# A change to a kernel

A Trainium2 kernel in raw Bass. Each change is traced through the code before it is run; then its result is given, and at the end why.

## The inputs

From the reference program:

~~~python
kernel_name = 'mk_seq_postln_d2_jaxref_r8_ea76f7'
~~~

The reference program's inputs, by name, type and shape:

~~~text
L0_attn_inputs: float32 [4, 512, 128]
L0_attn_ln_gamma: float32 [128]
L0_attn_ln_beta: float32 [128]
L0_attn_Wq: float32 [16, 16]
L0_attn_bq: float32 [16]
L0_attn_Wk: float32 [16, 16]
L0_attn_bk: float32 [16]
L0_attn_Wv: float32 [16, 16]
L0_attn_bv: float32 [16]
L0_attn_Wp: float32 [16, 16]
L0_attn_u_bias: float32 [8, 16]
L0_attn_v_bias: float32 [8, 16]
L0_attn_Wo: float32 [128, 128]
L0_attn_bo: float32 [128]
L0_ffn_rms_w: float32 [128]
L0_ffn_gate_w: float32 [8, 128]
L0_ffn_W1: float32 [8, 128, 512]
L0_ffn_b1: float32 [8, 512]
L0_ffn_W2: float32 [8, 512, 128]
L0_ffn_b2: float32 [8, 128]
L1_attn_W_in: float32 [128, 512]
L1_attn_b_in: float32 [512]
L1_attn_conv_w: float32 [256, 1, 3]
L1_attn_conv_b: float32 [256]
L1_attn_Wa: float32 [256, 256]
L1_attn_ba: float32 [256]
L1_attn_Wb: float32 [256, 256]
L1_attn_bb: float32 [256]
L1_attn_Wc: float32 [256, 256]
L1_attn_bc: float32 [256]
L1_attn_Wo: float32 [256, 128]
L1_attn_bo: float32 [128]
L1_attn_gamma: float32 [128]
L1_attn_beta: float32 [128]
L1_ffn_router_w: float32 [128, 14]
L1_ffn_w1: float32 [14, 128, 256]
L1_ffn_b1: float32 [14, 256]
L1_ffn_w2: float32 [14, 256, 128]
L1_ffn_b2: float32 [14, 128]
~~~

## The kernel

This version passes the check below. Parts that the changes do not touch are left out, as marked.

~~~python
from contextlib import ExitStack
import numpy as np
import concourse.bass as bass
from concourse import mybir
from concourse.alu_op_type import AluOpType as ALU
F32 = mybir.dt.float32
I32 = mybir.dt.int32
U32 = mybir.dt.uint32
ACT = mybir.ActivationFunctionType
AX = mybir.AxisListType
P = 128
B, S, D = 4, 512, 128
TB = S // P
NTOK = B * TB
H, DH = 8, 16
HG = 4
NG = H // HG
# ... lines 18 to 24 left out
HP = 32
STEPS = B * NG * 2 * TB
# ... lines 27 to 37 left out
    at, out = 0, {}
# ... lines 39 to 59 left out
def plan_attention():
    jobs, plan = [], []
    def put(event):
        if event[0] == "job":
            jobs.append(event[1:])
            plan.append(("job", len(jobs) - 1))
        else:
            plan.append(event)
    per = NG * 2 * TB
    later = {}
    def at(step, *events):
        later.setdefault(step, []).extend(events)
# ... lines 72 to 84 left out
    for b in range(1, B):
        base = per * (b - 1)
        first = 3 if b == 1 else 0
        at(base if b == 1 else base - 1, ("stats", b))
        at(base + first, ("normz", b))
        at(base + first + 1, ("job", "zT", b))
        at(base + first + 2, ("job", "k", b, 0), ("kb", b, 0))
        at(base + first + 3, ("job", "k", b, 1), ("kb", b, 1))
        at(base + 7, ("job", "t1", b, 0))
        at(base + 8, ("job", "t2", b, 0), ("q", b, 0))
        at(base + 9, ("job", "corr", b))
        at(base + 10, ("job", "t1", b, 1))
        at(base + 11, ("job", "t2", b, 1), ("q", b, 1))
        at(base + 13, ("job", "v", b), ("xbo", b))
    for m in range(1, B * NG):
        for i in range(TB):
            at(8 * m + 2 * i - 6, ("delta", m, i))
    for b in range(B):
        base = per * b
# ... lines 104 to 110 stand in the diff
        at(base + 23, ("post2", b))
        at(base + 24, ("rms", b))
# ... lines 113 to 123 stand in the diff
        if TB <= s < STEPS - TB:
# ... lines 125 to 134 stand in the diff
        for e in later.pop(s, []):
            put(e)
# ... lines 137 to 146 stand in the diff
    return [
        ("mean", 1), ("sum", 0), ("sum", 1), ("z", 0), ("turn", 0), ("in", 0), ("sum", 2), ("z", 1), ("sg", 0), ("turn", 1),
        ("conv", 0), ("sc", 0), ("in", 1), ("u", 0), ("sg", 1), ("z", 2), ("conv", 1), ("gate", 0, 0), ("turn", 2),
        ("sc", 1), ("u", 1), ("sum", 3), ("scan", 0, 0), ("gate", 0, 1), ("z", 3), ("scan", 0, 1), ("gate", 1, 0),
        ("in", 2), ("sg", 2), ("conv", 2), ("scan", 1, 0), ("out", 0), ("sc", 2), ("u", 2), ("turn", 3), ("gate", 1, 1),
        ("router", 0), ("scan", 1, 1), ("in", 3), ("sg", 3), ("x3", 0), ("conv", 3), ("gate", 2, 0), ("logits", 0),
        ("sc", 3), ("u", 3), ("scale", 0), ("scan", 2, 0), ("out", 1), ("rank", 0), ("weigh", 0), ("gate", 2, 1), ("scan", 2, 1),
        ("scatter", 0), ("x3", 1), ("router", 1), ("gate", 3, 0), ("logits", 1), ("scale", 1), ("scan", 3, 0), ("out", 2),
        ("rank", 1), ("weigh", 1), ("gate", 3, 1), ("x3", 2), ("scan", 3, 1), ("scatter", 1), ("router", 2), ("logits", 2),
        ("scale", 2), ("out", 3), ("rank", 2), ("weigh", 2), ("router", 3), ("x3", 3), ("scatter", 2), ("logits", 3), ("scale", 3),
        ("rank", 3), ("weigh", 3), ("scatter", 3)]
def build(nc, x_in, ca_in, ct_in, cb_in, wp0_in, wp1_in, out):
    jobs, plan = plan_attention()
    number = {j: k for k, j in enumerate(jobs)}
    power = {e: k + 1 for k, e in enumerate(e for e in plan if e[0] in ("stats", "post", "rms"))}
# ... lines 162 to 174 left out
    with ExitStack() as ctx:
        def sb(name, shape, dt=F32):
            return ctx.enter_context(nc.sbuf_tensor(name, shape, dt))
        def sem(name):
            return ctx.enter_context(nc.semaphore(name))
        banks = ctx.enter_context(nc.psum_tensor("banks", [P, 8, 512], F32))
        bank = [banks[:, i, :] for i in range(8)]
        ca = sb("ca", [P, WIDE_A])
        cb = sb("cb", [P, WIDE_B])
        def A(name, rows=slice(None)):
            at, w = COL_A[name]
            return ca[rows, at:at + w]
        def C(name, a=0, n=None, rows=slice(None)):
            at, w = COL_B[name]
            return cb[rows, at + a:at + a + (w - a if n is None else n)]
# ... lines 190 to 194 left out
        at = WIDE_T
# ... lines 196 to 218 left out
        xbw = sb("xb", [P, NTOK, DW1])
        xcw = sb("xc", [P, NTOK, DW])
        xb, xc = xbw[:, :, 0:D], xcw[:, :, 0:D]
# ... lines 222 to 229 left out
        cxT = att[:, beside + 2 * S:beside + 3 * S]
# ... lines 231 to 257 left out
        mv = sb("mv", [P, 2, TB, 2])
        rstd = sb("rstd", [P, 4, TB])
        dev = sb("dev", [P, 2, TB])
# ... lines 261 to 263 left out
        half = sb("half", [P, NTOK])
# ... lines 265 to 271 left out
        own_flat, upto_flat, run = (sb(n, [P, E1 * each]) for n in ("own", "upto_tile", "run"))
# ... lines 273 to 295 left out
        s_ct = [sem(f"s_ct{g}") for g in range(NG)]
# ... lines 297 to 306 left out
        s_x1 = sem("s_x1")
        s_xn2 = sem("s_xn2")
        s_xbo = sem("s_xbo")
        s_set = sem("s_set")
        s_pow = sem("s_pow")
        s_gstep = sem("s_gstep")
        s_v = sem("s_v")
# ... lines 314 to 322 left out
        s_job = sem("s_job")
        s_outd = sem("s_outd")
# ... lines 325 to 386 left out
        DA, PT, CTX, JOB = bank[4], bank[5], bank[6], bank[7]
        NHALF = STEPS // TB
        def place_of_step(s):
            m, u = divmod(s, 2 * TB)
            return m // NG, m % NG, s // TB, u // 2, 2 * (u % 2)
        early = {"pem": PT, "wqT": bank[4], "bias": PT, "zT": JOB, "fold": CTX, "k": bank[2], "t1a": bank[0], "t2a": bank[1],
                 "corr": JOB, "t1r": bank[3], "t2r": CTX}
        n_early = len(early)
        job_bank = [early[j[0]] if k < n_early else JOB for k, j in enumerate(jobs)]
# ... lines 396 to 408 stand in the diff
            return range(TB) if len(a) == 1 else range(a[1] * TB // 2, (a[1] + 1) * TB // 2)
        def parts(b, half_of=()):
            return b + 1 + (half_of[0] if half_of else 0)
        def queries(name):
            return slice(AHEAD if name[2:] == "r" else 0, AHEAD if name[2:] == "a" else S)
        def after(name, *where):
            return done[number[(name, *where)]]
        block = ctx.enter_context(nc.Block())
        @block.sync
        def _(eng):
# ... lines 419 to 421 left out
            for g in range(NG):
                mine = slice(g * WIDE_T // NG, (g + 1) * WIDE_T // NG)
# ... lines 424 to 427 left out
            for l, E in ((0, E0), (1, E1)):
                for k in range(E + 1):
                    eng.dma_start(xs[l][k * REGION:(k + 1) * REGION, :].rearrange("(t p) d -> p t d", p=P),
                                  zeros[:, 0:(DW, DW1)[l]].unsqueeze(1).broadcast_to([P, NTOK, (DW, DW1)[l]])).then_inc(s_zs[l], 16)
# ... lines 432 to 450 left out
            eng.wait_ge(*after("rank", B - 1, 1))
# ... lines 452 to 464 left out
        def _(eng):
            eng.memset(half[:, :], -0.5).then_inc(s_set, 1)
# ... lines 467 to 474 left out
            steps = [0]
            def rsqrt(var, dst, width, scale, eps, need):
                eng.wait_ge(*need)
                if steps[0]:
                    eng.wait_ge(s_gstep, steps[0])
                eng.tensor_scalar(dst, var, scale, eps, ALU.mult, ALU.add).then_inc(s_gstep, 1)
                steps[0] += 1
                eng.wait_ge(s_gstep, steps[0])
                eng.tensor_tensor(dst, dst, half[:, 0:width], ALU.pow).then_inc(s_pow, 1)
            def scatter(l, b, rows_from, *half_of):
# ... lines 485 to 492 left out
            for e in plan:
# ... lines 494 to 498 left out
                elif kind == "kd":
                    g = b
                    eng.wait_ge(s_ct[g], 16)
                    eng.tensor_tensor(T(f"kb{g}"), T(f"kb{g}"), T(f"ka{g}"), ALU.subtract).then_inc(s_kd, 1)
                elif kind == "normz" and b:
                    eng.wait_ge(s_job, number[("zT", b - 1)] + 1)
                    eng.wait_ge(s_pow, power[("stats", b)])
                    for t in range(TB):
                        eng.tensor_scalar(z[:, t, :], xa[:, b * TB + t, :], mv[:, 0, t, 0:1], rstd[:, 0, t:t + 1],
                                          ALU.subtract, ALU.mult).then_inc(s_z, 1)
                elif kind == "xbo":
# ... lines 510 to 514 left out
                    eng.tensor_tensor(xb[:, b * TB:(b + 1) * TB, :], xa[:, b * TB:(b + 1) * TB, :],
                                      A("bo").unsqueeze(1).broadcast_to([P, TB, D]), ALU.add).then_inc(s_xbo, 1)
                elif kind == "kb" and e[1:] != (0, 0):
                    g = e[2]
                    eng.wait_ge(*after("k", b, g))
                    if b >= 2:
                        eng.wait_ge(s_score, (b - 1) * NG * 2 * TB)
                    eng.wait_ge(s_kd, NG)
                    eng.tensor_tensor(kb[:, b % 2, g, :], ka[:, b % 2, g, :], T(f"kb{g}"), ALU.add).then_inc(s_kb, 1)
                elif kind == "q" and b:
# ... lines 525 to 527 left out
                    if b >= 2:
                        eng.wait_ge(s_score, (b - 1) * NG * 2 * TB)
# ... lines 530 to 536 left out
                elif kind == "delta":
                    m, i = e[1], e[2]
                    b, g = divmod(m, NG)
                    eng.wait_ge(*after("corr", b))
                    if m:
                        eng.wait_ge(s_fixed, 8 * (m - 1) + 2 * i + 2)
                    eng.tensor_tensor(delta[:, i, :, :], A("ident").unsqueeze(1).broadcast_to([P, HG, P]),
                                      corr[:, b % 2, i, g * HG:(g + 1) * HG].unsqueeze(2).broadcast_to([P, HG, P]),
                                      ALU.mult).then_inc(s_delta, 1)
                elif kind == "post" and b == B - 1:
                    i = slice(tiles_of(e[1:])[0], tiles_of(e[1:])[-1] + 1)
# ... lines 548 to 569 stand in the diff
                        eng.wait_ge(s_pow, power[("rms", b - 1)])
                    eng.tensor_scalar(dev[:, 0, :], mv[:, 1, :, 1], 1.0, 1e-5, ALU.mult, ALU.add).then_inc(s_gstep, 1)
                    eng.tensor_scalar(dev[:, 1, :], mv[:, 1, :, 1], 1.0 + 1e-6, 1e-11, ALU.mult, ALU.add)\
                       .then_inc(s_gstep, 1)
                    steps[0] += 2
                    eng.wait_ge(s_gstep, steps[0])
                    eng.tensor_tensor(rstd[:, 1:3, :], dev[:, :, :],
                                      half[:, 0:2 * TB].rearrange("p (k t) -> p k t", k=2), ALU.pow).then_inc(s_pow, 1)
                elif kind == "rms":
                    eng.wait_ge(s_pow, power[("post", b)])
                    eng.tensor_tensor(rstd[:, 3, :], dev[:, 0, :], rstd[:, 1, :], ALU.mult).then_inc(s_gstep, 1)
                    steps[0] += 1
                    eng.wait_ge(s_gstep, steps[0])
                    eng.tensor_tensor(rstd[:, 3, :], rstd[:, 3, :], rstd[:, 2, :], ALU.mult).then_inc(s_pow, 1)
                elif kind == "post2" and b < B - 1:
                    eng.wait_ge(s_pow, power[("post", b)])
                    for t in range(TB):
                        eng.tensor_scalar(xb[:, b * TB + t, :], xb[:, b * TB + t, :], mv[:, 1, t, 0:1],
                                          rstd[:, 1, t:t + 1], ALU.subtract, ALU.mult).then_inc(s_x1, 1)
# ... lines 589 to 606 left out
            def both_deviations(b):
                tiles = slice(b * TB, (b + 1) * TB)
                eng.wait_ge(s_var, nvar + place_of[(0, "sum", b)])
                eng.wait_ge(s_gstep, steps[0])
                eng.tensor_scalar(rstda[:, 0, tiles], mva[:, 0, tiles, 1], 0.25, 0.25e-5, ALU.mult, ALU.add)\
                   .then_inc(s_gstep, 1)
                eng.tensor_scalar(rstda[:, 1, tiles], mva[:, 0, tiles, 1], 1.0 + 1e-5, 1e-10, ALU.mult, ALU.add)\
                   .then_inc(s_gstep, 1)
                steps[0] += 2
                eng.wait_ge(s_gstep, steps[0])
                eng.tensor_tensor(rstda[:, :, tiles], rstda[:, :, tiles],
                                  half[:, 0:2 * TB].rearrange("p (k t) -> p k t", k=2), ALU.pow).then_inc(s_pow, 1)
# ... lines 619 to 643 left out
        def _(eng):
            for kind, *w in plan:
                if kind == "exp":
# ... lines 647 to 651 left out
                    eng.activation(prob[:, r, :], bank[r], ACT.Exp, bias=nmax[:, s % 2, jj:jj + 1]).then_inc(s_exp, 1)
# ... lines 653 to 660 left out
                elif kind == "ctx":
# ... lines 662 to 664 left out
                    if m:
                        eng.wait_ge(s_job, number[("ctxT", m - 1)] + 1)
                    eng.activation(cxr[:, i], CTX[:, i], ACT.Copy).then_inc(s_cx, 1)
                elif kind == "job" and acts(jobs[w[0]]):
# ... lines 669 to 671 left out
                    eng.wait_ge(s_job, k + 1)
# ... lines 673 to 678 left out
                    elif name == "zT":
                        if b:
                            eng.wait_ge(s_job, number[("t2", b - 1, NG - 1)] + 1)
# ... lines 682 to 684 left out
                    elif name == "xT":
                        eng.wait_ge(s_job, number[("logits", b - 1)] + 1)
                        eng.activation(xnT2[:, i], job_bank[k][:, i], ACT.Copy).then_inc(s_outa, 1)
                    else:
                        if b:
                            eng.wait_ge(s_job, number[("out", b - 1)] + 1)
                        eng.activation(cxT[:, i], job_bank[k][:, i], ACT.Copy).then_inc(s_outa, 1)
# ... lines 692 to 707 left out
            eng.activation(few[:, 0:1], half[:, 0:1], ACT.Sigmoid).then_inc(s_outa, 1)
            for kind, b, *half_of in middle:
                r = b % 2
                if kind == "mean":
                    eng.wait_ge(s_mean, 1)
                    eng.activation(rw[:, :], bank[7][:, 0:E1], ACT.Copy).then_inc(s_rw, 1)
                elif kind == "turn":
# ... lines 715 to 718 left out
                    eng.activation(xns[r], bank[6], ACT.Identity, bias=R("beta1"), scale=R("gamma1")).then_inc(s_copied, 1)
                elif kind == "in":
                    eng.wait_ge(s_cwb, NC)
                    for c in range(NC):
# ... lines 723 to 725 left out
                        eng.activation(pj[:, r, c, :], bank[c], ACT.Identity, bias=R("bin", c, 1)).then_inc(s_rpe, 1)
# ... lines 727 to 739 left out
                elif kind == "gate":
                    c = half_of[0]
                    for q, (dst, f, bias) in enumerate(((gb, ACT.Sigmoid, "bb"), (ga, ACT.Sigmoid, "ba"),
# ... lines 743 to 747 left out
                        eng.activation(dst[:, r, c, :], bank[4 + v % 2], f, bias=R(bias, c, 1)).then_inc(s_ract, 1)
# ... lines 749 to 755 left out
                elif kind == "router":
                    eng.wait_ge(s_turn, turn[(kind, b)])
                    if b:
                        eng.wait_ge(s_turn, turn[("logits", b - 1)])
                    eng.activation(xnT2[:, :], bank[6], ACT.Copy).then_inc(s_copied, 1)
            def turned(m):
# ... lines 762 to 764 left out
                eng.activation(xTs[:, m % RING, :], bank[6][:, 0:P], ACT.Copy).then_inc(s_xTs[1], 1)
# ... lines 766 to 789 left out
        def _(eng):
# ... lines 791 to 795 left out
            def warm(n, into):
                for _ in range(n):
                    eng.matmul(into, ident, ca[:, 0:into.shape[-1]], start=True, stop=True)
            def ranks(l, b, into, *half_of):
                E = (E0, E1)[l]
                i0, n = tiles_of((b, *half_of))[0], len(tiles_of((b, *half_of)))
                into_te = into[:, 0:n * E].rearrange("p (t e) -> p t e", t=n)
                eng.wait_ge(s_pick[l], parts(b, half_of))
                eng.matmul(into_te, C("upper"), own_[:, 0:E, i0 + 1:i0 + n + 1].rearrange("p e t -> p t e"),
                           start=True, stop=False)
                mm = eng.matmul(into_te, C("ones"), upto_tile[:, 0:E, i0:i0 + n].rearrange("p e t -> p t e"),
                                start=False, stop=True)
                if b == B - 1 and i0 + n == TB:
# ... lines 809 to 816 stand in the diff
                    b, g, _, i, j0 = place_of_step(s)
                    r = b % 2
                    if s >= 2:
                        eng.wait_ge(s_exp, 2 * (s - 2) + 2)
                    else:
                        for name in (("t1a", "t2a"), ("k", "t1r"))[s]:
                            eng.wait_ge(*after(name, 0, 0))
                    if s:
                        eng.wait_ge(s_diag, s)
                    if i == 0 and j0 == 0:
                        eng.wait_ge(*(s_q, NG * (b - 1) + g + 1) if b else (s_q0, 1 + 2 * g))
                        eng.wait_ge(s_kb, NG * b + g + 1)
                    if s == 2:
                        eng.wait_ge(s_q0, 2)
                    mine, split = slice(i * P, (i + 1) * P), i * P
                    def diagonal(jj):
                        rows = slice(HP * (j0 + jj), HP * (j0 + jj + 1))
                        return eng.matmul(DA[:, jj * P:(jj + 1) * P], qa[rows, r, g, mine], ka[rows, r, g, mine],
                                          start=True, stop=True)
                    def before(jj):
                        rows = slice(HP * (j0 + jj), HP * (j0 + jj + 1))
# ... lines 838 to 840 left out
                    def behind(jj):
                        rows = slice(HP * (j0 + jj), HP * (j0 + jj + 1))
# ... lines 843 to 878 left out
                elif kind == "tile":
                    i = w[0]
                    v, b, g = STEPS // TB - 1, B - 1, NG - 1
                    eng.wait_ge(s_pTs, 2 * (STEPS - TB) + 4 * (i - 1))
                    eng.wait_ge(s_cx, B * NG)
                    for t in range(TB):
                        for j in range(HG):
                            h = g * HG + j
                            mm = eng.matmul(CTX[HP * j:HP * (j + 1), i * P:(i + 1) * P], vv[:, b % 2, t, h * HP:(h + 1) * HP],
                                            probT[:, v % 2, j, t, i % 2 * P:(i % 2 + 1) * P],
                                            start=(t == 0), stop=(t == TB - 1))
                    mm.then_inc(s_pv, TB // 2)
                elif kind == "job":
# ... lines 892 to 898 stand in the diff
                    if jobs[k] in late:
                        eng.wait_ge(s_exp, 2 * STEPS)
                    used[at_bank] = k
                    if name == "pem":
                        mm = eng.matmul(bk[:, 0:H], A("wp"), A("pem"), start=True, stop=True)
                    elif name == "wqT":
                        mm = eng.transpose(bk[:, 0:P], A("wq"), ident)
                    elif name == "wo":
                        eng.wait_ge(s_cols, 6)
                        for g in range(NG):
                            mm = eng.matmul(bk[g * HG * DH:(g + 1) * HG * DH, 0:P], sel, A(f"wo{g}"), start=True, stop=True)
                    elif name == "fold":
                        eng.wait_ge(*after("wqT", 0))
                        for n, m in enumerate(("m1_0", "m2_0", "m1_1", "m2_1")):
                            mm = eng.matmul(bk[:, n * P:(n + 1) * P], wqT, A(m), start=True, stop=True)
# ... lines 914 to 942 left out
                    elif name == "corr":
# ... lines 944 to 946 left out
                        for t in range(TB):
                            mm = eng.matmul(bk[:, t * H:(t + 1) * H], xnT[:, t * P + 1:(t + 1) * P + 1],
                                            few[:, 4:4 + H], start=True, stop=True)
                    elif name == "ctxT":
                        eng.wait_ge(s_cx, parts(a[0], a[1:]))
                        for t in tiles_of(a):
                            mm = eng.transpose(bk[:, t * P:(t + 1) * P], cxr[:, t * P:(t + 1) * P], ident)
                    elif name == "cxT":
                        eng.wait_ge(*after("ctxT", NG * a[0] + NG - 1, *a[1:]))
                        for t in tiles_of(a):
                            mm = eng.transpose(bk[:, t * P:(t + 1) * P], cxq[:, t, :], ident)
                    elif name == "out":
                        eng.wait_ge(*after("cxT", *a))
                        eng.wait_ge(*after("wo", 0))
                        for t in tiles_of(a):
# ... lines 962 to 968 stand in the diff
                        eng.wait_ge(*after("xT", *a))
                        eng.wait_ge(s_cb, 16)
                        for n, t in enumerate(tiles_of(a)):
                            mm = eng.matmul(bk[:, n * E0:(n + 1) * E0], xnT2[:, t * P:(t + 1) * P], C("gate"),
                                            start=True, stop=True)
                    elif name == "rank":
                        mm = ranks(0, a[0], bk, *a[1:])
# ... lines 976 to 984 stand in the diff
                    eng.wait_ge(s_xload[l][m % LOADS], (m // LOADS + 1) * 16)
                    if m:
                        eng.wait_ge(s_xTs[l], m)
                    eng.transpose(bank[6][:, 0:P], xt[:, m, 0:D], ident).then_inc(s_xT[l], 1)
                def hidden(m, r, first):
                    eng.wait_ge(s_xTs[l], m + 1)
                    eng.wait_ge(s_wb[l], m + 1)
                    if not first:
                        eng.wait_ge(s_act[l], (m - (RING - 1)) * CH)
                    for c in range(CH):
                        mm = eng.matmul(bank[r][:, c * P:(c + 1) * P], wbuf[:, r, c * P:(c + 1) * P], xTs[:, r, :],
# ... lines 996 to 1015 left out
            for kind, b, *half_of in middle:
# ... lines 1017 to 1019 left out
                if kind == "mean":
                    eng.wait_ge(s_cr, 16)
                    eng.wait_ge(s_cen, 1)
                    eng.matmul(bank[7][:, 0:E1], cen[:, :], R("router"), start=True, stop=True).then_inc(s_mean, 1)
# ... lines 1024 to 1028 left out
                elif kind == "in":
                    eng.wait_ge(s_copied, copied[("turn", b)])
                    eng.wait_ge(s_cr, 16)
                    for c in range(2 * NC):
# ... lines 1033 to 1036 left out
                        eng.matmul(bank[c], R("win", c * P, P), xns[r], start=True, stop=True).then_inc(s_rp, 1)
# ... lines 1038 to 1072 left out
                elif kind == "rank":
                    eng.wait_ge(s_took, took[("logits", b)])
                    ranks(1, b, bank[6]).then_inc(s_turn, 1)
            experts(1, NT1, F1)
        @block.vector
        def _(eng):
            last = [None]
            tally = {}
            def count(s):
                tally[s.name] = tally.get(s.name, 0) + 1
                last[0] = (s, tally[s.name])
                return s
            def own():
                eng.wait_ge(*last[0])
            eng.memset(work[:, 0:2 * P], 1.0).then_inc(count(s_warm), 1)
            def stats(rows, half_, sem_out, tiles=range(TB)):
                own()
                for t in tiles:
                    eng.bn_stats(st[:, t, :], rows(t)).then_inc(count(s_v), 1)
                own()
                for t in tiles:
                    eng.bn_aggr(mv[:, half_, t, :], st[:, t, :]).then_inc(count(sem_out if t == tiles[-1] else s_v), 1)
# ... lines 1095 to 1099 left out
            def choose(l, b, logits, freed, *half_of):
# ... lines 1101 to 1109 left out
                if b == 0:
                    eng.memset(mine[:, :, 0:1], 0.0).then_inc(count(s_v), 1)
                eng.tensor_reduce(top, by_tile(logits, E), AX.X, ALU.max).then_inc(count(s_v), 1)
# ... lines 1113 to 1116 left out
                eng.scalar_tensor_tensor(out=chosen, in0=part, scalar=0.0, in1=K(f"rev{l}", 0, N),
                                         op0=ALU.is_ge, op1=ALU.mult).then_inc(count(s_v), 1)
                own()
                eng.tensor_reduce(best, by_tile(chosen, E), AX.X, ALU.max).then_inc(count(s_v), 1)
                own()
                eng.tensor_tensor(mine[:, :, i.start + 1:i.stop + 1].rearrange("p e t -> p t e"), by_tile(chosen, E),
                                  over_e(best, E), ALU.is_equal).then_inc(count(s_v), 1)
# ... lines 1124 to 1128 left out
            def put_in_place(l, b, found, freed, *half_of):
# ... lines 1130 to 1138 left out
                eng.tensor_reduce(place, by_tile(chosen, E), AX.X, ALU.add).then_inc(count(s_v), 1)
# ... lines 1140 to 1142 left out
                if b < B - 1:
                    eng.tensor_copy(own_[:, 0:E, 0:1], upto_tile[:, 0:E, TB:TB + 1]).then_inc(count(s_v), 1)
            def tabulate(l, totals, nt, width):
# ... lines 1146 to 1155 left out
                eng.tensor_tensor(over, totals.unsqueeze(2).broadcast_to([1, E, NTOK]),
                                  K(f"thr{l}", rows=first).rearrange("p (e i) -> p e i", e=E), ALU.is_gt)\
                   .then_inc(count(s_v), 1)
                own()
                eng.tensor_reduce(ntile, over, AX.X, ALU.add).then_inc(count(s_v), 1)
                own()
                eng.tensor_tensor_scan(upto, C("ones", 0, E, rows=first), ntile, 0.0, ALU.mult, ALU.add)\
                   .then_inc(count(s_v), 1)
                own()
                eng.tensor_tensor(slots, upto.unsqueeze(1).broadcast_to([1, nt, E]), number_of, ALU.is_le)\
                   .then_inc(count(s_v), 1)
                own()
                eng.tensor_reduce(tex, slots, AX.X, ALU.add).then_inc(count(s_v), 1)
                eng.tensor_tensor(held, slots, ntile.unsqueeze(1).broadcast_to([1, nt, E]), ALU.mult)\
                   .then_inc(count(s_v), 1)
# ... lines 1171 to 1173 left out
                eng.tensor_scalar(region, tex, float(-REGION), float(E * REGION), ALU.mult, ALU.add).then_inc(count(s_v), 1)
                eng.tensor_reduce(before, held, AX.X, ALU.add).then_inc(count(s_v), 1)
                own()
                eng.tensor_tensor(rest, number_of[:, :, 0], before, ALU.subtract).then_inc(count(s_v), 1)
# ... lines 1178 to 1180 left out
            def gates(l, E):
                own()
                eng.wait_ge(s_rte, l + 1)
                eng.tensor_reduce(total, lg[:, 0:NTOK * E].rearrange("p (i e) -> p i e", e=E), AX.X, ALU.add)\
                   .then_inc(count(s_v), 1)
                own()
                eng.reciprocal(sm[:, 4, :], total).then_inc(count(s_v), 1)
                own()
            for kind, *w in plan:
                if kind == "cols":
# ... lines 1191 to 1198 left out
                    eng.tensor_copy(colB, col[:, 0:1].broadcast_to([P, P])).then_inc(count(s_cols), 1)
# ... lines 1200 to 1205 left out
                elif kind in ("qa", "qr"):
# ... lines 1207 to 1209 left out
                    eng.tensor_tensor(qa[:, 0, 0, part], t1[:, part], t2[:, part], ALU.add).then_inc(count(s_v), 1)
                    own()
                    eng.wait_ge(s_set, 4)
                    eng.tensor_scalar(t3[:, ready], qa[:, 0, 0, ready], A("pmask")[:, 1:2], None, ALU.mult)\
                       .then_inc(count(s_v), 1)
# ... lines 1215 to 1218 left out
                elif kind == "ids":
                    eng.tensor_reduce(rowsum[:, :], A("tri"), AX.X, ALU.add).then_inc(count(s_v), 1)
# ... lines 1221 to 1224 left out
                elif kind == "numbers":
                    eng.memset(run[:, :], 1.0).then_inc(count(s_v), 1)
                    own()
                    eng.memset(run[:, :].rearrange("p (e i) -> p e i", i=each)[:, :, 0:1], 0.0).then_inc(count(s_v), 1)
                    eng.wait_ge(s_cb, 16)
                    for rows in (xcw, xbw):
                        eng.tensor_scalar(rows[:, :, D].bitcast(I32), C("thr0", 0, NTOK), rowsum[:, 0:1], -1.0,
                                          ALU.add, ALU.add).then_inc(count(s_v), 1)
# ... lines 1233 to 1237 left out
                elif kind == "score":
# ... lines 1239 to 1248 left out
                    if j0 == 0:
                        eng.wait_ge(s_delta, TB * (NG * b + g) + i + 1)
                    eng.tensor_tensor(beside_, beside_, delta[:, i, j0:j0 + 2, 0:wide], ALU.add).then_inc(count(s_v), 1)
# ... lines 1252 to 1255 left out
                elif kind == "normz" and w[0] == 0:
                    eng.wait_ge(s_pow, power[("stats", 0)])
                    for t in range(TB):
                        eng.tensor_scalar(z[:, t, :], xa[:, t, :], mv[:, 0, t, 0:1], rstd[:, 0, t:t + 1],
                                          ALU.subtract, ALU.mult).then_inc(s_z, 1)
                elif kind == "q" and w[0] == 0:
                    g = w[1]
                    own()
                    eng.tensor_tensor(qa[:, 0, g, 0:S], t1[:, :], t2[:, :], ALU.add).then_inc(count(s_v), 1)
                    own()
                    eng.wait_ge(s_set, 5)
                    eng.tensor_scalar(t3[:, :], qa[:, 0, g, 1:QW], A("pmask")[:, 0:1], None, ALU.mult)\
                       .then_inc(count(s_v), 1)
# ... lines 1269 to 1287 stand in the diff
                elif kind == "post":
                    b = w[0]
                    stats(lambda t: xb[:, b * TB + t, :], 1, s_var, tiles_of(w))
                elif kind == "job" and not acts(jobs[w[0]]):
                    k = w[0]
                    name, *a = jobs[k]
                    bk = job_bank[k]
                    own()
                    eng.wait_ge(s_job, k + 1)
                    if name == "pem":
                        eng.tensor_copy(pm1[:, :], bk[:, 0:H]).then_inc(count(s_outd), 1)
                    elif name == "bias":
                        eng.tensor_tensor(few[:, 0:4], bk[:, 0:4], col[:, 4:8], ALU.add).then_inc(count(s_v), 1)
                        eng.tensor_copy(few[:, 4:4 + 2 * H], bk[:, 4:4 + 2 * H]).then_inc(count(s_outd), 1)
                    elif name == "k":
# ... lines 1303 to 1305 left out
                        if b >= 2:
                            eng.wait_ge(s_score, (b - 1) * NG * 2 * TB)
                            eng.wait_ge(s_kb, NG * (b - 1))
                        eng.scalar_tensor_tensor(out=ka[:, b % 2, g, :], in0=bk, scalar=A(f"bk{g}"),
                                                 in1=T(f"ka{g}"), op0=ALU.add, op1=ALU.add).then_inc(count(s_outd), 1)
                    elif name == "v":
                        if a[0] >= 2:
                            eng.wait_ge(s_pv, (a[0] - 1) * 2 * NG * TB)
                        eng.wait_ge(s_vset, 2)
                        for t in range(TB):
                            eng.tensor_tensor(vv[:, a[0] % 2, t, :].rearrange("p (h d) -> p h d", h=H)[:, :, 0:DH],
                                              bk[:, t * D:(t + 1) * D].rearrange("p (h d) -> p h d", h=H),
                                              A("bv").rearrange("p (h d) -> p h d", h=H)[:, :, 0:DH], ALU.add)\
                               .then_inc(count(s_outd if t == TB - 1 else s_v), 1)
                    elif name[0] == "t":
                        b, g = a
                        n = NG * b + g
                        eng.wait_ge(s_ct[g], 16)
                        if n > NG:
                            eng.wait_ge(s_q, n - NG)
                        dst, turned_by, at = (t1, "cos", 2 * g) if name[1] == "1" else (t2, "sin", 2 * g + 1)
                        part = queries(name)
                        eng.scalar_tensor_tensor(out=dst[:, part], in0=bk[:, part], scalar=few[:, at:at + 1],
                                                 in1=T(f"{turned_by}{g}")[:, part], op0=ALU.add, op1=ALU.mult)\
                           .then_inc(count(s_outd), 1)
                    elif name == "corr":
                        b = a[0]
                        if b >= 2:
                            eng.wait_ge(s_delta, TB * NG * (b - 1))
# ... lines 1335 to 1340 stand in the diff
                        rows = bk.rearrange("p (t j d) -> p t j d", t=TB, j=HG)[:, i]
                        eng.reciprocal(rinv[:, i, :], rows[:, :, :, DH]).then_inc(count(s_v), 1)
                        own()
                        if b and g == 0:
                            eng.wait_ge(s_job, number[("cxT", b - 1)] + 1)
                        eng.tensor_tensor(cxq[:, i, g * HG * DH:(g + 1) * HG * DH].rearrange("p t (j d) -> p t j d", j=HG),
                                          rows[:, :, :, 0:DH],
                                          rinv[:, i, :].unsqueeze(3).broadcast_to([P, len(tiles_of(a)), HG, DH]),
                                          ALU.mult).then_inc(count(s_outd), 1)
                    elif name == "out":
                        b = a[0]
                        eng.wait_ge(s_xbo, b + 1)
                        i = slice(tiles_of(a)[0], tiles_of(a)[-1] + 1)
                        rows = xb[:, b * TB + i.start:b * TB + i.stop, :]
                        eng.tensor_tensor(rows, bk.rearrange("p (t d) -> p t d", t=TB)[:, i, :], rows, ALU.add)\
                           .then_inc(count(s_outd), 1)
                    elif name == "xT":
                        if a[0]:
                            eng.wait_ge(s_job, number[("logits", a[0] - 1)] + 1)
                        eng.tensor_copy(xnT2[:, :], bk).then_inc(count(s_outd), 1)
# ... lines 1361 to 1366 left out
            def experts(l, nt, F, width, wp):
# ... lines 1368 to 1374 left out
                def turned(m, r, first):
# ... lines 1376 to 1378 left out
                    eng.tensor_copy(xTs[:, r, :], bank[6][:, 0:P]).then_inc(s_xTs[l], 1)
# ... lines 1380 to 1421 left out
            def stats_of(rows, k, tiles):
                own()
                for t in tiles:
                    eng.bn_stats(sta[:, t, :], rows[:, t, :]).then_inc(count(s_v), 1)
                own()
                for t in tiles:
                    eng.bn_aggr(mva[:, k, t, :], sta[:, t, :]).then_inc(count(s_var if t == tiles[-1] else s_v), 1)
            def normed_of(dst, rows, k, tiles, sem_each, stat=0):
                own()
                for t in tiles:
                    eng.tensor_scalar(dst(t), rows[:, t, :], mva[:, stat, t, 0:1], rstda[:, k, t:t + 1],
                                      ALU.subtract, ALU.mult).then_inc(count(sem_each), 1)
            def returned(l, b, tiles):
                eng.wait_ge(s_gath[b], 16)
                own()
                for t in tiles:
                    eng.scalar_tensor_tensor(out=xc[:, t, :], in0=xa[:, t, :], scalar=sm[:, 4, t:t + 1],
                                             in1=xb[:, t, :], op0=ALU.mult, op1=ALU.add).then_inc(count(s_v), 1)
                stats_of(xc, 0, tiles)
# ... lines 1441 to 1446 stand in the diff
               .then_inc(count(s_cen), 1)
            for c in range(NC):
                eng.tensor_tensor(cwb[:, c:c + 1], R("cw", 3 * c + 2, 1), R("bin", c, 1), ALU.mult).then_inc(count(s_cwb), 1)
            for kind, b, *half_of in middle:
                r = b % 2
                tiles = range(b * TB, (b + 1) * TB)
                if kind == "sum":
                    returned(0, b, tiles)
                elif kind == "z":
                    eng.wait_ge(s_pow, npow + place_of[(0, "sum", b)])
                    if b:
                        eng.wait_ge(s_turn, turn[("turn", b - 1)])
                    normed_of(lambda t: z[:, t - b * TB, :], xc, 1, tiles, s_z1)
                elif kind == "conv":
                    for c in range(NC):
                        eng.wait_ge(s_rpe, 2 * (NC * b + c) + 2)
                        own()
                        for k in (1, 0):
                            late = 2 - k
                            eng.scalar_tensor_tensor(out=cv[:, r, c, late:S], in0=pj[:, r, c, 0:S - late],
                                                     scalar=R("cw", 3 * c + k, 1), in1=cv[:, r, c, late:S],
                                                     op0=ALU.mult, op1=ALU.add)\
                               .then_inc(count(s_v if k else s_conv), 1)
# ... lines 1470 to 1494 left out
                elif kind == "x3":
                    eng.wait_ge(s_pow, npow + place_of[(0, "out", b)])
                    normed_of(lambda t: xb[:, t, :], xc, 0, tiles, s_x3)
                elif kind == "scale":
                    eng.wait_ge(s_pow, npow + place_of[(0, "out", b)])
# ... lines 1500 to 1503 left out
                elif kind == "weigh":
                    eng.wait_ge(s_odds, 2 * (b + 1))
                    eng.reciprocal(odds[:, 1, :], odds[:, 1, :]).then_inc(count(s_v), 1)
                    own()
                    eng.tensor_tensor(odds[:, 0, :], odds[:, 0, :], odds[:, 1, :], ALU.mult).then_inc(count(s_v), 1)
                    own()
                    eng.tensor_reduce(sm[:, 1, b * TB:(b + 1) * TB], by_tile(odds[:, 0, :], E1), AX.X, ALU.add)\
                       .then_inc(count(s_v), 1)
# ... lines 1512 to 1521 left out
            for b in range(B):
# ... lines 1523 to 1528 left out
                for t in range(b * TB, b * TB + BY_DVE):
                    eng.tensor_scalar(xa[:, t, :], xb[:, t, :], xbw[:, t, D:D + 1], scale1[:, t:t + 1],
                                      ALU.subtract, ALU.mult).then_inc(s_fin_v, 1)
def kernel(**inputs):
# ... lines 1533 to 1621 left out
    args = [nc.dram_tensor(n + "_in", v.shape, F32, kind="ExternalInput").ap() for n, v in arrays.items()]
    args.append(nc.dram_tensor("out", (B, S, D), F32, kind="ExternalOutput").ap())
# ... lines 1624 to 1626 left out
~~~

## The check

Each version is built for the chip and then run in the instruction-level simulator with its race detector on. The run must end, and the outputs must be finite and agree with the reference within bounds. A version can fail by a data race, a semaphore race, a deadlock, NaN or inf, wrong values, a read of memory that it has not written, or a refusal by the build. The simulator fills memory that was never written with NaN and refuses most reads of bytes that still belong to an earlier tile.

## Change 1, to the kernel above

~~~diff
--- before.py
+++ after.py
@@ -104,7 +104,7 @@
         at(base + 12, ("job", "ctxT", 2 * b))
         if b == B - 1:
             break
-        sooner = 4 if b == B - 2 else 0
+        sooner = (base + 31) // (STEPS - 1) * 5
         at(base + 20, ("job", "ctxT", 2 * b + 1))
         at(base + 21, ("job", "cxT", b))
         at(base + 22, ("job", "out", b), ("post", b))
@@ -113,11 +113,12 @@
         at(base + 28 - sooner // 2, ("xn2", b))
         at(base + 30 - sooner, ("job", "xT", b))
         at(base + 31 - sooner, ("job", "logits", b))
-        at(base + 32 - sooner + (b == B - 2), ("job", "rank", b))
-        at(base + 33 - sooner + (b == B - 2), ("scatter", b))
+        at(base + 32 - sooner, ("job", "rank", b))
+        at(base + 33 - sooner, ("scatter", b))
     end, m, b = STEPS, B * NG - 1, B - 1
-    at(end - 2, ("ctx", m, 0), ("job", "ctxT", m, 0))
-    at(end - 1, ("job", "cxT", b, 0))
+    at(end - 4, ("ctx", m, 0))
+    at(end - 3, ("job", "ctxT", m, 0))
+    at(end - 2, ("job", "cxT", b, 0), ("tile", TB - 2))
     plan += [("score", 0), ("exp", 0, 0), ("exp", 0, 1), ("qr", 0), ("ids", 0), ("score", 1)]
     for s in range(STEPS):
         plan.append(("turn", s, 0))
@@ -125,10 +126,10 @@
             plan.append(("values", s // TB - 1, s % TB))
             if (s // TB - 1) % 2 == 1 and s % TB == TB - 1:
                 plan.append(("ctx", (s // TB - 1) // 2))
-        elif STEPS - TB <= s < STEPS - TB + 2:
-            plan += [("values", STEPS // TB - 2, t) for t in (2 * (s % 2), 2 * (s % 2) + 1)]
+        elif s == STEPS - TB:
+            plan += [("values", STEPS // TB - 2, t) for t in range(TB)]
         elif s == STEPS - 1:
-            plan.append(("tile", TB - 2))
+            put(("job", "out", b, 0))
         plan.append(("turn", s, 1))
         if s + 1 < STEPS:
             plan += [("exp", s + 1, 0), ("exp", s + 1, 1)]
@@ -137,10 +138,10 @@
         if s + 2 < STEPS:
             plan.append(("score", s + 2))
     assert not later, later
-    for event in (("tile", TB - 1), ("ctx", m, 1), ("job", "ctxT", m, 1), ("job", "out", b, 0), ("post", b, 0), ("rms", b, 0),
-                  ("job", "cxT", b, 1), ("job", "out", b, 1), ("post", b, 1), ("rms", b, 1), ("post2", b, 0), ("xn2", b, 0),
-                  ("job", "xT", b, 0), ("job", "logits", b, 0), ("post2", b, 1), ("xn2", b, 1), ("job", "xT", b, 1),
-                  ("job", "rank", b, 0), ("job", "logits", b, 1), ("scatter", b, 0), ("job", "rank", b, 1), ("scatter", b, 1)):
+    for event in (("post", b, 0), ("pre", b, 0), ("xn2", b, 0), ("tile", TB - 1), ("ctx", m, 1), ("job", "xT", b, 0),
+                  ("job", "ctxT", m, 1), ("job", "logits", b, 0), ("job", "cxT", b, 1), ("job", "out", b, 1), ("post", b, 1),
+                  ("job", "rank", b, 0), ("pre", b, 1), ("xn2", b, 1), ("scatter", b, 0), ("job", "xT", b, 1),
+                  ("job", "logits", b, 1), ("job", "rank", b, 1), ("scatter", b, 1), ("rms", b, 0), ("rms", b, 1)):
         put(event)
     return jobs, plan
 def plan_recurrence():
@@ -396,13 +397,14 @@
         by_act = ("wqT", "fold", "zT", "cxT", "wo")
         done, n_of = [], {"a": 0, "d": 0}
         def acts(j):
-            return j[0] in by_act or (j[0] == "xT" and len(j) == 3)
+            return (j[0] in by_act or (j[0] == "xT" and len(j) == 3)) and j != ("cxT", B - 1, 0)
         for j in jobs:
             e = "a" if acts(j) else "d"
             n_of[e] += 1
             done.append((s_outa if e == "a" else s_outd, n_of[e]))
-        late = {("ctxT", B * NG - 1, 1): 0, ("cxT", B - 1, 1): 1, ("out", B - 1, 1): 2, ("xT", B - 1, 0): 3,
-                ("logits", B - 1, 0): 0, ("xT", B - 1, 1): 1, ("rank", B - 1, 0): 2, ("logits", B - 1, 1): 3}
+        last_m, last_b = B * NG - 1, B - 1
+        late = {("xT", last_b, 0): 0, ("ctxT", last_m, 1): 1, ("logits", last_b, 0): 2, ("cxT", last_b, 1): 3,
+                ("out", last_b, 1): 0, ("xT", last_b, 1): 1, ("logits", last_b, 1): 2}
         for j, k in late.items():
             job_bank[number[j]] = bank[k]
         def tiles_of(a):
@@ -548,22 +550,17 @@
                     eng.wait_ge(s_var, variance[e])
                     if e[2] == 0:
                         eng.wait_ge(s_pow, power[("rms", b - 1)])
+                    eng.tensor_scalar(dev[:, 1, i], mv[:, 1, i, 1], 1.0 + 1e-6, 1e-11, ALU.mult, ALU.add)\
+                       .then_inc(s_gstep, 1)
+                    steps[0] += 1
+                    eng.wait_ge(s_gstep, steps[0])
+                    eng.tensor_tensor(rstd[:, 2, i], dev[:, 1, i], half[:, 0:TB // 2], ALU.pow).then_inc(s_pow, 1)
+                elif kind == "rms" and b == B - 1:
+                    i = slice(tiles_of(e[1:])[0], tiles_of(e[1:])[-1] + 1)
                     eng.tensor_scalar(dev[:, 0, i], mv[:, 1, i, 1], 1.0, 1e-5, ALU.mult, ALU.add).then_inc(s_gstep, 1)
                     steps[0] += 1
                     eng.wait_ge(s_gstep, steps[0])
                     eng.tensor_tensor(rstd[:, 1, i], dev[:, 0, i], half[:, 0:TB // 2], ALU.pow).then_inc(s_pow, 1)
-                elif kind == "rms" and b == B - 1:
-                    i = slice(tiles_of(e[1:])[0], tiles_of(e[1:])[-1] + 1)
-                    eng.tensor_scalar(dev[:, 1, i], mv[:, 1, i, 1], 1.0 + 1e-6, 1e-11, ALU.mult, ALU.add)\
-                       .then_inc(s_gstep, 1)
-                    eng.wait_ge(s_pow, power[("post", b, e[2])])
-                    eng.tensor_tensor(rstd[:, 3, i], dev[:, 0, i], rstd[:, 1, i], ALU.mult).then_inc(s_gstep, 1)
-                    steps[0] += 2
-                    eng.wait_ge(s_gstep, steps[0])
-                    eng.tensor_tensor(rstd[:, 2, i], dev[:, 1, i], half[:, 0:TB // 2], ALU.pow).then_inc(s_gstep, 1)
-                    steps[0] += 1
-                    eng.wait_ge(s_gstep, steps[0])
-                    eng.tensor_tensor(rstd[:, 3, i], rstd[:, 3, i], rstd[:, 2, i], ALU.mult).then_inc(s_pow, 1)
                 elif kind == "post":
                     eng.wait_ge(s_var, variance[e])
                     if b:
@@ -809,8 +806,8 @@
                     mm = eng.matmul(into[:, TB * E:(TB + 1) * E], C("ones"), upto_tile[:, 0:E, TB], start=True, stop=True)
                 return mm
             used = {}
-            filler = {"cxT": ((), (P,)), "out": ((), (512, 512)), "xT": ((P,), (P,)), "logits": ((), (512,)),
-                      "rank": ((), (512,) * 7)}
+            filler = {("logits", B - 1, 0): (P,), ("cxT", B - 1, 1): (2 * P,), ("rank", B - 1, 0): (512, 256),
+                      ("xT", B - 1, 1): (P,), ("logits", B - 1, 1): (512,), ("rank", B - 1, 1): (512,) * 7}
             for kind, *w in plan:
                 if kind == "score":
                     s = w[0]
@@ -892,7 +889,7 @@
                     k = w[0]
                     name, *a = jobs[k]
                     bk = job_bank[k]
-                    bk_name = early[name] if k < n_early else JOB
+                    bk_name = early[name] if k < n_early else bank[late[jobs[k]]] if jobs[k] in late else JOB
                     at_bank = next(n for n in range(8) if bank[n] is bk_name)
                     if at_bank in used:
                         eng.wait_ge(*done[used[at_bank]])
@@ -962,7 +959,7 @@
                             mm = eng.matmul(bk[:, t * D:(t + 1) * D], cxT[:, t * P:(t + 1) * P], wo[:, :],
                                             start=True, stop=True)
                     elif name == "xT":
-                        eng.wait_ge(s_xn2, TB * a[0] + tiles_of(a)[-1] + 1)
+                        eng.wait_ge(s_xn2, TB * a[0] + a[1] + 1 if len(a) == 2 else TB * (a[0] + 1))
                         for t in tiles_of(a):
                             mm = eng.transpose(bk[:, t * P:(t + 1) * P], xc[:, a[0] * TB + t, :], ident)
                     elif name == "logits":
@@ -976,9 +973,8 @@
                     mm.then_inc(s_job, 1)
                     if k < n_early and name in ("wqT", "bias", "t2r"):
                         warm(1 + (name == "t2r"), PT[:, 0:2 * P] if name == "t2r" else CTX[:, 0:2 * P])
-                    if len(a) == 2 and name in filler:
-                        for n in filler[name][a[1]]:
-                            warm(1, PT[:, 0:n])
+                    for n in filler.get(jobs[k], ()):
+                        warm(1, PT[:, 0:n])
             def experts(l, nt, F):
                 CH = F // P
                 def transpose(m):
@@ -1269,19 +1265,26 @@
                     own()
                     eng.scalar_tensor_tensor(out=qb[:, 0, g, :], in0=qa[:, 0, g, 0:S], scalar=A("pmask")[:, 1:2],
                                              in1=t3[:, :], op0=ALU.mult, op1=ALU.add).then_inc(count(s_q0), 1)
-                elif kind == "post2" and w[0] == B - 1:
+                elif kind == "pre":
                     b = w[0]
+                    own()
+                    for t in tiles_of(w):
+                        eng.scalar_tensor_tensor(out=xc[:, b * TB + t, :], in0=xb[:, b * TB + t, :],
+                                                 scalar=mv[:, 1, t, 0:1], in1=C("rms"),
+                                                 op0=ALU.subtract, op1=ALU.mult).then_inc(count(s_v), 1)
+                elif kind == "xn2" and w[0] == B - 1:
+                    b, i = w[0], slice(tiles_of(w)[0], tiles_of(w)[-1] + 1)
+                    rows = xc[:, b * TB + i.start:b * TB + i.stop, :]
                     eng.wait_ge(s_pow, power[("post", *w)])
-                    for t in tiles_of(w):
-                        eng.tensor_scalar(xb[:, b * TB + t, :], xb[:, b * TB + t, :], mv[:, 1, t, 0:1],
-                                          rstd[:, 1, t:t + 1], ALU.subtract, ALU.mult).then_inc(count(s_x1), 1)
-                    own()
+                    own()
+                    eng.tensor_tensor(rows, rows, rstd[:, 2, i].unsqueeze(2).broadcast_to([P, TB // 2, D]), ALU.mult)\
+                       .then_inc(count(s_xn2), 1)
                 elif kind == "xn2":
                     b = w[0]
                     eng.wait_ge(s_cb, 16)
-                    eng.wait_ge(s_x1, TB * b + tiles_of(w)[-1] + 1)
-                    eng.wait_ge(s_pow, power[("rms", *w)])
-                    for t in tiles_of(w):
+                    eng.wait_ge(s_x1, TB * (b + 1))
+                    eng.wait_ge(s_pow, power[("rms", b)])
+                    for t in range(TB):
                         eng.scalar_tensor_tensor(out=xc[:, b * TB + t, :], in0=xb[:, b * TB + t, :],
                                                  scalar=rstd[:, 3, t:t + 1], in1=C("rms"),
                                                  op0=ALU.mult, op1=ALU.mult).then_inc(count(s_xn2), 1)
@@ -1335,6 +1338,10 @@
                         eng.tensor_tensor(corr[:, b % 2, :, :], bk[:, 0:TB * H].rearrange("p (t h) -> p t h", t=TB),
                                           few[:, 4 + H:4 + 2 * H].unsqueeze(1).broadcast_to([P, TB, H]), ALU.add)\
                            .then_inc(count(s_outd), 1)
+                    elif name == "cxT":
+                        i = slice(tiles_of(a)[0] * P, (tiles_of(a)[-1] + 1) * P)
+                        eng.wait_ge(s_job, number[("out", a[0] - 1)] + 1)
+                        eng.tensor_copy(cxT[:, i], bk[:, i]).then_inc(count(s_outd), 1)
                     elif name == "ctxT":
                         b, g = divmod(a[0], NG)
                         i = slice(tiles_of(a)[0], tiles_of(a)[-1] + 1)
@@ -1441,6 +1448,10 @@
             npow = len(power)
             tabulate(0, JOB[0:1, TB * E0:(TB + 1) * E0], NT0, WW0)
             gates(0, E0)
+            for t in range(TB):
+                eng.wait_ge(s_pow, power[("rms", B - 1, 2 * t // TB)])
+                eng.tensor_scalar(xb[:, (B - 1) * TB + t, :], xb[:, (B - 1) * TB + t, :], mv[:, 1, t, 0:1],
+                                  rstd[:, 1, t:t + 1], ALU.subtract, ALU.mult).then_inc(count(s_x1), 1)
             experts(0, NT0, F0, WW0, wp0)
             eng.wait_ge(s_cr, 16)
             eng.scalar_tensor_tensor(out=cen[:, :], in0=C("ones"), scalar=-1.0 / D, in1=A("ident"), op0=ALU.mult, op1=ALU.add)\
~~~

### Trace

1. The hunks in order.
- `sooner` becomes `(base + 31) // (STEPS - 1) * 5`; rank and scatter lose the `(b == B - 2)` term; ctx, ctxT and cxT of the last half move to end-4, end-3 and end-2, and ("tile", TB-2) joins end-2.
- All four "values" of the last window go at s = STEPS-TB; job ("out", b, 0) is put at s = STEPS-1.
- The tail is reordered, with new "pre" events; "post2" of the last batch is gone and "rms" goes last.
- `acts` excludes ("cxT", B-1, 0); `late` is remapped to banks 0..3 with 7 jobs; ("rank", B-1, 0) is no longer late.
- GpSimd: post of the last batch writes rstd[:, 2, i], rms writes rstd[:, 1, i].
- PE: filler keyed by job; `bk_name` uses the late bank; the xT wait on s_xn2 changes.
- DVE: pre, xn2, a cxT copy, and a deferred s_x1 normalisation before experts(0).

2. Constants. B=4, TB=4, NG=2, so STEPS = 32*2 = 64... checked: B*NG*2*TB = 4*2*2*4 = 64. per = 16. base for b=2 is 32: (32+31)//63*5 = 5. For b=1: 47//63 = 0. For b=0: 0. b=3 breaks first. So sooner = 5 for b=2 only.

3. The schedule of b=2, base 32: post2 at 55, rms at 56, line 112 unseen, xn2 at 56+4-2 = 58 (28-5//2 = 26, so 32+26 = 58), xT at 57, logits at 58, rank at 59, scatter at 60. Corrected: 32+30-5 = 57 for xT, while xn2 stands at 32+28-2 = 58. So job xT of batch 2 precedes xn2 of batch 2 in the plan. Before the change, sooner=4: xn2 at 32+28-2 = 58 and xT at 32+30-4 = 58, xn2 first within the same step because its `at` is earlier. Now xT at 57 comes before xn2 at 58.

4. Does that order hang? PE at xT waits `eng.wait_ge(s_xn2, ... TB * (a[0] + 1))` = 12. The increments come from DVE executing xn2 of b=2 in plan order. DVE walks the same plan: kind "job" with jobs xT of len 2 (("xT", 2)), for which `acts` is false because len(j) == 3 fails, so DVE handles ("job", xT): `own()`, then `eng.wait_ge(s_job, k + 1)`. s_job reaches k+1 only when PE finishes xT, and PE's xT waits for s_xn2 ≥ 12. DVE's xn2(2) sits later in DVE's own stream, at step 58.

5. Is there anything between that lets xn2 come earlier? The put of a job event: `plan.append(("job", len(jobs) - 1))` places it at the position of the pop. `for e in later.pop(s, []): put(e)` runs in step order, so step 57 events precede step 58 events. All engines walk `for kind, *w in plan`. DVE's xn2 branch for w[0]=2 is `elif kind == "xn2": b = w[0]`, incrementing s_xn2 via count(s_xn2) four times, t in range(TB).

6. Could s_xn2 already hold 12? Batches 0 and 1 give 4 each: 8. The last batch's xn2 comes in the tail, after. So 8 < 12 and the wait cannot be met. The integer arithmetic needs a second check: 5 // 2 = 2, `28 - sooner // 2` = 26, base+26 = 58. `30 - sooner` = 25, base+25 = 57. With the old 4: 26 and 26. The order indeed inverts.7. The cycle, with k as the number of ("xT", 2):
- PE stops at the xT job on s_xn2 ≥ 12, so `mm.then_inc(s_job, 1)` for k never issues.
- DVE stops at the same plan entry on s_job ≥ k+1, before its xn2(2) instructions.
- The other reading, that another engine could raise s_xn2, fails on the printed code: the only printed increments are DVE's `count(s_xn2)`, in the two xn2 branches. The four of batch 2 stand behind the blocked wait on the same in-order queue, and the Trainium skill's PSUM page states that the VectorE queue is strict FIFO.

8. Could the build stop it first? `assert not later` wants every key below the loop's end at 64. The largest key is end-2 = 62; scatter of b=2 is at 32+33-5 = 60 and scatter of b=1 at 49, so nothing remains. `late[jobs[k]]` is indexed only where `jobs[k] in late`, and its values 0..3 index `bank`. The old keys removed from `late` leave rank on JOB, and `number[j]` exists for all seven keys, since the tail puts each of those jobs. This closes without a refusal.

9. The remaining places, briefly. rstd[:, 2, i] is written by GpSimd's post branch with s_pow, and DVE's xn2 waits `power[("post", *w)]`, so that read is ordered. rstd[:, 1, i] is written by rms, and the deferred loop waits `power[("rms", B - 1, 2 * t // TB)]`: for t=0,1 that is half 0, for t=2,3 half 1, which matches `tiles_of`. GpSimd's post with e[2]==0 waits for power of ("rms", 2), which is raised at step 56 of the plan, ahead of the stall.

10. Order of tail increments on s_xn2: the last-batch xn2 increments once per half, so 13 and 14. PE's wait is `TB * a[0] + a[1] + 1` = 13 and 14. These counts agree.

11. The DVE cxT copy for ("cxT", 3, 0) waits s_job for `number[("out", 2)] + 1`, put at step 54; the job itself is at 62. That count is met earlier in job order. The operands are PSUM in and SBUF out, fp32, which the skill's PSUM page allows for VectorE. Banks 0..3 for late jobs are guarded by `eng.wait_ge(s_exp, 2 * STEPS)` and `done[used[at_bank]]`. Part of the score and value code is left out, so the last "values" and "tile" ordering cannot be followed fully.

12. Everything up to step 57 of the plan keeps the old placement for batches 0 and 1, since sooner is 0 there as before. The changed events of the tail lie after the stall in every queue that matters.

13. Weighing: the inversion of ("job", "xT", 2) at 57 and ("xn2", 2) at 58 is certain on every schedule, because PE and DVE each stand in program order on the other's later instruction. Nothing found earlier in the stream fails before it. The forecast is a deadlock: PE on s_xn2 at 8 of 12, DVE on s_job.

Verdict before the run: it deadlocks (chance of passing: 3 in 100).

### Result

The version deadlocked.

~~~text
DeadlockException: Deadlock detected!
simulate(): machine quiescent with 13 timeline(s) still parked — deadlock:
  Core 0: PE waits for DVE, DVE waits for PE.
  Core 0: PE is stuck at I-4800 (Matmult, kernel.py:964): s_xn2 (Sem121) is 8 and must be >= 12. DVE I-6946 (TensorScalarPtr, kernel.py:1288) would add 1, but comes 7 instructions after I-6934, where DVE is stuck; 5 more instructions would add to it.
  Core 0: DVE is stuck at I-6934 (EventSemaphore, just before kernel.py:1367): s_job (Sem136) is 61 and must be >= 62. PE I-4803 (Matmult, kernel.py:964) would add 1, but comes 3 instructions after I-4800, where PE is stuck; 15 more instructions would add to it.
  Core 0: PL is stuck at I-1191 (RegisterMove, just before kernel.py:493): s_pos0 (Sem115) is 2 and must be >= 3. DVE I-6980 (TensorScalarPtr, kernel.py:1137) would add 1, but comes 27 instructions after I-6934, where DVE is stuck; 2 more instructions would add to it.
  Core 0: SP is stuck at I-86 (DMACopy, kernel.py:445): s_pv (Sem134) is 54 and must be >= 64. PE I-4822 (Matmult, kernel.py:872) would add 1, but comes 19 instructions after I-4800, where PE is stuck; 7 more instructions would add to it.
  Core 0: ACT is stuck at I-2396 (EventSemaphore, 
~~~

## Trying a fix

Step 3 found it: for b=2 the odd `sooner` of 5 puts `("job", "xT", 2)` at 57 and `("xn2", 2)` at 58. That is PE's `s_xn2` at 8 of 12 against DVE's `s_job` at 61 of 62. Rounding the half of `sooner` up restores the order and keeps 5.

~~~diff
--- before.py
+++ after.py
@@ -111,5 +111,5 @@
         at(base + 23, ("post2", b))
         at(base + 24, ("rms", b))
-        at(base + 28 - sooner // 2, ("xn2", b))
+        at(base + 28 - (sooner + 1) // 2, ("xn2", b))
         at(base + 30 - sooner, ("job", "xT", b))
         at(base + 31 - sooner, ("job", "logits", b))
~~~

For b=2, xn2 moves to 32+28-3 = 57, behind rms at 56. It shares step 57 with xT but is registered first, so DVE reaches 12 before its own xT wait. Batches 0 and 1 stay put. The risk is the tail, which the stall hid: the last batch now raises s_xn2 only to 14, and a left-out wait could expect 16. The printed waits agree with 13 and 14, so a pass is likely. Chance of passing: 85 in 100.

The patched version passed the check.

The pass confirms the cause: with `("xn2", 2)` at 57, registered before xT, the cycle is gone and no second fault shows. The patched version was not run on a chip. The patch cures the fault and keeps `sooner` at 5. It gives up one step between batch 2's rms and its xn2. The wait for 16 that the forecast feared in left-out lines did not appear. Moving xT to 58 would also restore the order.

## Why change 1 failed

PE and DVE both walk one plan in order, so an event that raises a semaphore has to stand before the event that makes its own engine wait on the consumer. `at` keeps events by step and, within a step, in the order of registration. Before the change that second rule protected these lines: both events fell in one step, and the xn2 line comes first.

A chip would hang too: the waits come from the code, and the debugging page lists an unsatisfiable set of semaphore waits as a cause of hangs.

The trace in hindsight. The forecast was right. Steps 3 and 4 decided it, and the first run's message confirms them.

Step 1 is false in "ctx, ctxT and cxT of the last half": the moved events are `("ctx", m, 0)`, `("job", "ctxT", m, 0)` and `("job", "cxT", b, 0)`, that is half 0, the first half of the last batch. Step 3's "line 112 unseen" is false as well: line 112 is the printed `at(base + 24, ("rms", b))`, which falls at 56 for batch 2. Step 5 says too much in "All engines walk `for kind, *w in plan`": GpSimd's printed loop is `for e in plan:`, and no loop over the plan is printed for SP. PE and DVE, on which the case turns, do use the quoted loop. None of these touched the finding.

Step 7's claim about who raises `s_xn2` covers printed lines only; the message names DVE as the engine that would add to it. Step 11 left the tile and value ordering open on left-out lines; the patched version shows no failure there under this check.

To carry over. When plan offsets of one producer and its consumer are scaled by different expressions (`sooner // 2` against `sooner`), compute both steps for every batch. Where the producer's engine itself waits for the consumer at the consumer's event, check that the producer's event still comes first in the order that both engines walk.
